# A change to a kernel

A Trainium2 kernel in raw Bass for eight cores. Each change is traced through the code before it is run; then its result is given, and at the end why.

## The inputs

From the reference program:

~~~python
kernel_name = 'mk_conv_preact_d2_conv_nchw1024_ae31a1'
~~~

The reference program's inputs, by name, type and shape, before any split over the cores:

~~~text
x: float32 [128, 1024, 14, 14]
L1_conv_w1: float32 [256, 1024, 1, 1]
L1_conv_w2: float32 [256, 256, 3, 3]
L1_conv_w3: float32 [1024, 256, 1, 1]
L1_conv_g1: float32 [256]
L1_conv_b1: float32 [256]
L1_conv_m1: float32 [256]
L1_conv_v1: float32 [256]
L1_conv_g2: float32 [256]
L1_conv_b2: float32 [256]
L1_conv_m2: float32 [256]
L1_conv_v2: float32 [256]
L1_conv_g3: float32 [1024]
L1_conv_b3: float32 [1024]
L1_conv_m3: float32 [1024]
L1_conv_v3: float32 [1024]
~~~

## The kernel

This version passes the check below. Parts that the changes do not touch are left out, as marked.

~~~python
from contextlib import ExitStack
import concourse.bass as bass
from concourse import mybir
F32 = mybir.dt.float32
F32R = mybir.dt.float32r
ALU = mybir.AluOpType
ACT = mybir.ActivationFunctionType
CORES = 8
P = 128
SIDE = 14
S = SIDE * SIDE
C = 1024
CJ = C // P
MID = 256
MC = MID // P
S1 = S - P
TAPS = 9
POINTS = 4
TILES = SIDE // 2
HALF = TILES * 2 * SIDE
SLOTS = 5
ZB = 4
BANKS = 4
ROW = 2 * SIDE
WARM_UPS = 12, 10
GROUP_PARTS = 4
GN_EPS = 1e-5
BN_EPS = 1e-5
W1, W2, W3 = CJ * MID, MC * TAPS * MID, MC * C
BN_COLS = MC + MC + CJ
BN_LAST = 2 * MC
STAT_PIECES = 4
TO_POINTS = 1, 2, 0, 3
OF_POINTS = 0, 2, 3, 1
CONSTS = S + S1 + P
def build(nc, x, weights, bn, identity, consts, out):
# ... lines 37 to 40 left out
    with ExitStack() as ctx:
        def sb(name, shape, dt=F32):
            return ctx.enter_context(nc.sbuf_tensor(name, shape, dt))
        def sem(name):
            return ctx.enter_context(nc.semaphore(name))
# ... lines 46 to 93 left out
        conv_ps = [ctx.enter_context(nc.psum_tensor(f"conv_ps{b}", [P, 512], F32)) for b in range(BANKS)]
        gram_ps = [ctx.enter_context(nc.psum_tensor(f"gram_ps{s}", [P, 512], F32)) for s in range(2)]
        corner_ps = ctx.enter_context(nc.psum_tensor("corner_ps", [P, 512], F32))
        stat_ps = ctx.enter_context(nc.psum_tensor("stat_ps", [P, 512], F32))
# ... lines 98 to 117 left out
        def fa_of(n):
            return fa_second if n == 1 else fa
        def f_signals(norm, n, half=1):
            if n >= 2:
                return n + 3
            return 2 * n + half + 1 if norm == 0 else n + 2 * half + 1
        def f_js(n, half):
            return slice(half * CJ // 2, (half + 1) * CJ // 2) if n < 2 else slice(0, CJ)
        def centered_ready(norm, n):
            by_scalar, by_vector = centered[norm], centered_by_vector[norm]
            if norm == 0:
                return (by_vector, n) if 1 <= n <= 2 else (by_scalar, 1 if n == 0 else n - 1)
            return (by_vector, n) if n else (by_scalar, 1)
        def corner_of(n):
            return conv_ps[BANKS - 1] if n == 1 else corner_ps
        PRODUCTS = ((0, 0), (0, 1), (1, 0))
        x_loaded = [[sem(f"x_loaded{i}{s}") for s in range(2)] for i in range(SLOTS)]
# ... lines 135 to 194 left out
        def valid(j):
            return 0 <= j < pairs
        def after(eng, s, value):
            if value > 0:
                eng.wait_ge(s, value)
        def bank_of(stage, m):
            return (0, 2, 3, 1)[m % BANKS] if stage == 3 else m
        def uses_of(t, stage, m):
            if stage == 1:
                return 3 * t
            return 3 * t + 1 + m // BANKS if m % BANKS in (0, 3) else 2 * t + m // BANKS
        def points_at(m, point):
            bank = conv_ps[(2 if m == 0 else 0) + (point in (0, 3))]
            half = HALF * (point in (2, 3))
            return bank[:, half:half + HALF]
        block = ctx.enter_context(nc.Block())
        @block.sync
        def _(sp):
            def load(n):
                slot, s = n // 2 % SLOTS, n % 2
                sp.dma_start(x_ring[:, slot, s].rearrange("p j n -> p (j n)"), x_rows[n]
                             ).then_inc(x_loaded[slot][s], 16)
# ... lines 217 to 239 left out
            def store(t, half, parts=2, part=None):
                part = half if part is None else part
                js = slice(part * CJ // parts, (part + 1) * CJ // parts)
                sp.wait_ge(added, CJ * t + js.stop)
                sp.dma_start(out_pairs[t][:, :, js.start * S:js.stop * S],
                             x_ring[:, t % SLOTS, :, js].rearrange("p s j n -> p s (j n)")
                             ).then_inc(stored[half][t % SLOTS], 16)
# ... lines 247 to 263 left out
        def _(pool):
            nc.gpsimd.memset(ones[:, :], 1.0).then_inc(ones_done, 1)
            def u_terms_of(t):
                pool.wait_ge(scale_done[1], t + 1)
                pool.wait_ge(neg_mean_done[1], t + 1)
                after(pool, u_done, 2 * t)
                slot = t % SLOTS
                nc.gpsimd.tensor_tensor(u_scale[:, :], scale[1][:, slot], ones[:, 0:1].to_broadcast([P, 2]), ALU.add)
                nc.gpsimd.tensor_tensor(u_mean[:, :], neg_mean[0][:, slot], neg_mean[1][:, slot], ALU.add
                                        ).then_inc(u_terms, 1)
                pool.wait_ge(u_terms, 2 * t + 1)
                nc.gpsimd.tensor_tensor(u_shift[:, :, :], bn_shift[:, BN_LAST:].unsqueeze(1).to_broadcast([P, 2, CJ]),
                                        u_mean[:, :].unsqueeze(2).to_broadcast([P, 2, CJ]), ALU.subtract
                                        ).then_inc(u_terms, 1)
            def u_of(n):
                pool.wait_ge(u_terms, 2 * (n // 2) + 2)
                pool.wait_ge(f_lo[1], f_signals(1, n))
                at = x_ring[:, n // 2 % SLOTS, n % 2]
                for j in range(CJ):
                    last = nc.gpsimd.tensor_scalar(at[:, j], at[:, j], u_scale[:, n % 2:n % 2 + 1],
                                                   u_shift[:, n % 2, j:j + 1], ALU.mult, ALU.add)
                last.then_inc(u_done, 1)
            def w2_points_of(k):
                if k == 0:
                    pool.wait_ge(w2_loaded, 16)
                else:
                    pool.wait_ge(w2_points, 3)
                for dx in range(3):
# ... lines 292 to 300 left out
            def w2_lo_of():
                k = 1
                pool.wait_ge(w2_hi, k + 1)
                for lo, raw, hi in ((w2_parts[1][:, k, 0:3], w2_raw[:, k], w2_parts[0][:, k, 0:3]),
                                    (w2_parts[1][:, k, 3:4], all_rows[:, k:k + 1], w2_parts[0][:, k, 3:4])):
                    last = nc.gpsimd.tensor_tensor(lo.rearrange("p i d o -> p (i d o)"), raw.rearrange("p i n -> p (i n)"),
                                                   hi.rearrange("p i d o -> p (i d o)").bitcast(F32), ALU.subtract)
                last.then_inc(w2_lo[1], 1)
# ... lines 309 to 350 left out
        def _(act):
            def root_var(n, j):
                act.wait_ge(var_done[n], j + 1)
                nc.scalar.activation(std[n][:, :], var[n][:, :], ACT.Sqrt).then_inc(std_done[n], 1)
            def center(norm, n):
                act.wait_ge(neg_mean_done[norm], n // 2 + 1)
                at = x_ring[:, n // 2 % SLOTS, n % 2]
                nc.scalar.activation(at, at, ACT.Identity, bias=neg_mean[norm][:, n // 2 % SLOTS, n % 2:n % 2 + 1]
                                     ).then_inc(centered[norm], 1)
            def f1_hi_of(n, half=1):
                act.wait_ge(*centered_ready(0, n))
                act.wait_ge(scale_done[0], n // 2 + 1)
                after(act, gram_done, n if n >= 3 else n - 1)
                js = f_js(n, half)
                nc.scalar.activation(fa_of(n)[:, js, 0], x_ring[:, n // 2 % SLOTS, n % 2, js], ACT.Identity,
                                     scale=scale[0][:, n // 2 % SLOTS, n % 2:n % 2 + 1]).then_inc(f_hi[0], 1)
            def f2_hi_of(n, half=1):
                act.wait_ge(*centered_ready(1, n))
                act.wait_ge(scale_done[1], n // 2 + 1)
                if n >= 2:
                    act.wait_ge(filled[bank_of(1, 1)], uses_of(n // 2 - 1, 1, 1) + 1)
                js = f_js(n, half)
                nc.scalar.activation(fb_hi[:, n % 2, js], x_ring[:, n // 2 % SLOTS, n % 2, js], ACT.Identity,
                                     scale=scale[1][:, n // 2 % SLOTS, n % 2:n % 2 + 1]).then_inc(f_hi[1], 1)
            def copy_hl(n):
                act.wait_ge(diag_done, n + 1)
                after(act, clamped, n - 1)
                nc.scalar.activation(hl0[:, n % 2], gram_ps[n % 2][:, S:2 * S], ACT.Copy)
                nc.scalar.activation(hl1[:, n % 2], corner_of(n)[0:S1, S1:S1 + S], ACT.Copy).then_inc(hl_copied, 1)
            def root_d(n):
                s = n % 2
                act.wait_ge(clamped, n + 1)
                nc.scalar.activation(d0[:, s], d0[:, s], ACT.Sqrt, bias=sq0[:, s:s + 1], scale=-1.0)
                nc.scalar.activation(d1[:, s], d1[:, s], ACT.Sqrt, bias=sq1[:, s:s + 1], scale=-1.0
                                     ).then_inc(rooted, 1)
            def square_of_x1(n):
                s = n % 2
                act.wait_ge(x1_done, n + 1)
                after(act, group_summed[1], n // 2)
                after(act, moments_done[1], n)
                nc.scalar.activation(square_dump[:, :, :], x_ring[:, n // 2 % SLOTS, s], ACT.Square,
                                     scale=(CJ * S) ** -0.5, accum_out=moments[1][:, s, 1:2]
                                     ).then_inc(moments_done[1], 1)
            def gain_of(n):
                s = n % 2
                act.wait_ge(m_spread, n + 1)
                after(act, x1_done, n - 1)
                nc.scalar.activation(gain[:, s], gram_ps[s][:, 0:S], ACT.Identity, bias=1.0,
                                     scale=scale[0][:, n // 2 % SLOTS, s:s + 1]).then_inc(gain_done, 1)
            def square1(t, m):
                bank, uses = bank_of(1, m), uses_of(t, 1, m)
                act.wait_ge(filled[bank], uses + 1)
                if t == 0 and m == 0:
                    act.wait_ge(bn_chain, 9)
                    act.wait_ge(h1_edges, 1)
                after(act, v_made, 2 * (t - 1) + m + 1)
                rows = h1[:, m, 1:SIDE + 1].rearrange("p y c -> p (y c)")
                nc.scalar.activation(rows.rearrange("p (n s) -> p s n", s=2),
                                     conv_ps[bank][:, 0:2 * S].rearrange("p (s n) -> p s n", s=2),
                                     ACT.Square, bias=1.0).then_inc(squared[bank], 1)
                act.wait_ge(squared[bank], uses + 1)
                nc.scalar.activation(rows, rows, ACT.Identity, bias=bn_shift[:, m:m + 1],
                                     scale=bn_scale[:, m:m + 1]).then_inc(affine[0], 1)
            def v_hi_of(t, k):
                act.wait_ge(v_made, 2 * t + k + 1)
                after(act, points_03, 2 * t)
                nc.scalar.activation(v_parts[:, k, 0], v_raw[:, k], ACT.Copy).then_inc(v_hi, 1)
            def copy_point_2(t, m):
                act.wait_ge(points_12, 2 * t + m + 1)
                after(act, sums_12, 2 * t + m)
                nc.scalar.activation(point_2[:, :], points_at(m, 2), ACT.Copy).then_inc(point_2_copied, 1)
            def square2(t, m):
                act.wait_ge(rows_done, 2 * t + m + 1)
                nc.scalar.activation(z[:, m], z[:, m], ACT.Square, bias=1.0).then_inc(squared_2, 1)
                act.wait_ge(squared_2, 2 * t + m + 1)
                nc.scalar.activation(z[:, m], z[:, m], ACT.Identity, bias=bn_shift[:, MC + m:MC + m + 1],
                                     scale=bn_scale[:, MC + m:MC + m + 1]).then_inc(affine[1], 1)
            def h_hi_of(t, m):
                act.wait_ge(affine[1], 2 * t + m + 1)
                after(act, filled[bank_of(3, CJ - 1)], uses_of(t - 1, 3, CJ - 1) + 1 if t else 0)
                nc.scalar.activation(h_parts[:, 0, m], z[:, m], ACT.Copy).then_inc(h_hi, 1)
            def square3(t, j):
                bank, uses = bank_of(3, j), uses_of(t, 3, j)
                act.wait_ge(filled[bank], uses + 1)
                if 2 <= j < 4:
                    act.wait_ge(h_lo, 2 * t + j - 1)
                else:
                    after(act, added, CJ * t + j - 3)
                nc.scalar.activation(z[:, (j + 2) % ZB].rearrange("p (s n) -> p s n", s=2),
                                     conv_ps[bank][:, 0:2 * S].rearrange("p (n s) -> p s n", s=2),
                                     ACT.Square, bias=1.0).then_inc(squared[bank], 1)
            def w3_hi_of():
                act.wait_ge(w3_loaded, 16)
                act.wait_ge(gram_done, 2)
                nc.scalar.activation(w3_parts[0].rearrange("p k j o -> p (k j o)"), w3_raw, ACT.Copy
                                     ).then_inc(w3_hi, 1)
            def step(t):
                b, e = valid(t + 1), valid(t + 2)
                n, n_next = 2 * t + 2, 2 * t + 4
                if b:
                    copy_hl(n)
                    f1_hi_of(n + 1)
                square1(t, 0)
                v_hi_of(t, 0)
                square1(t, 1)
                if b:
                    root_d(n)
                v_hi_of(t, 1)
                if b:
                    copy_hl(n + 1)
                if t == 0:
                    w3_hi_of()
                if e:
                    root_var(0, t + 2)
                    center(0, n_next)
                if b:
                    gain_of(n)
                    root_d(n + 1)
                if e:
                    f1_hi_of(n_next)
                if b:
                    square_of_x1(n)
                copy_point_2(t, 0)
                square2(t, 0)
                h_hi_of(t, 0)
                if b:
                    gain_of(n + 1)
                if e:
                    center(0, n_next + 1)
                if b:
                    square_of_x1(n + 1)
                copy_point_2(t, 1)
                square2(t, 1)
                h_hi_of(t, 1)
                if b:
                    root_var(1, t + 1)
                    f2_hi_of(n)
                if not e:
                    square3(t, 0)
                if b:
                    f2_hi_of(n + 1)
                for j in range(0 if e else 1, CJ):
                    square3(t, j)
            def w2_hi_of(k):
                act.wait_ge(w2_points, 3 * k + 3)
                nc.scalar.activation(w2_parts[0][:, k, 0:3].rearrange("p i d o -> p (i d o)"),
                                     w2_raw[:, k].rearrange("p i n -> p (i n)"), ACT.Copy)
                nc.scalar.activation(w2_parts[0][:, k, 3].rearrange("p d o -> p (d o)"), all_rows[:, k], ACT.Copy
                                     ).then_inc(w2_hi, 1)
            act.wait_ge(bn_chain, 1)
            nc.scalar.activation(bn_std[:, :], bn_in[:, 3, :], ACT.Sqrt).then_inc(bn_std_done, 1)
            root_var(0, 0)
            center(0, 0)
            for n in range(2):
                for half in range(2):
                    f1_hi_of(n, half)
            act.wait_ge(w1_loaded, 16)
            nc.scalar.activation(w1_parts[0][:, :, :], w1_raw.rearrange("p (j o) -> p j o", j=CJ), ACT.Copy
                                 ).then_inc(w1_hi, 1)
            copy_hl(0)
            copy_hl(1)
            root_d(0)
            root_d(1)
            gain_of(0)
            gain_of(1)
            w2_hi_of(0)
            square_of_x1(0)
            square_of_x1(1)
            root_var(0, 1)
            root_var(1, 0)
            center(1, 0)
            for half in range(2):
                f2_hi_of(0, half)
                f2_hi_of(1, half)
            f1_hi_of(2)
            w2_hi_of(1)
            center(0, 3)
            for t in range(pairs):
                step(t)
        @block.vector
        def _(dve):
            def batchnorm():
                dve.wait_ge(bn_std_done, 1)
                nc.vector.reciprocal(bn_std[:, :], bn_std[:, :]).then_inc(bn_chain, 1)
                dve.wait_ge(bn_chain, 2)
                nc.vector.tensor_tensor(bn_scale[:, :], bn_in[:, 3, :], bn_std[:, :], ALU.mult).then_inc(bn_chain, 1)
                dve.wait_ge(bn_chain, 3)
                nc.vector.tensor_tensor(bn_scale[:, :], bn_scale[:, :], bn_std[:, :], ALU.mult).then_inc(bn_chain, 1)
                dve.wait_ge(bn_chain, 4)
                nc.vector.tensor_scalar(bn_scale[:, :], bn_scale[:, :], -0.5, 1.5, ALU.mult, ALU.add
                                        ).then_inc(bn_chain, 1)
                dve.wait_ge(bn_chain, 5)
                nc.vector.tensor_tensor(bn_std[:, :], bn_scale[:, :], bn_std[:, :], ALU.mult).then_inc(bn_chain, 1)
                dve.wait_ge(bn_chain, 6)
                nc.vector.tensor_tensor(bn_scale[:, :], bn_in[:, 0, :], bn_std[:, :], ALU.mult).then_inc(bn_chain, 1)
                dve.wait_ge(bn_chain, 7)
                nc.vector.tensor_tensor(bn_shift[:, :], bn_in[:, 2, :], bn_scale[:, :], ALU.mult).then_inc(bn_chain, 1)
                dve.wait_ge(bn_chain, 8)
                nc.vector.tensor_tensor(bn_shift[:, :], bn_in[:, 1, :], bn_shift[:, :], ALU.subtract).then_inc(bn_chain, 1)
            def stat_pieces(n, which=range(STAT_PIECES)):
                slot, s = n // 2 % SLOTS, n % 2
                row = x_ring[:, slot, s].rearrange("p (a j) n -> p a (j n)", a=STAT_PIECES)
                for a in which:
                    if n < 2 and a == 0:
                        dve.wait_ge(x_half_loaded[s], 16)
                    elif a == 0 or n < 2 and a == STAT_PIECES // 2:
                        dve.wait_ge(x_loaded[slot][s], 16 * (n // 2 // SLOTS) + 16)
                    last = nc.vector.bn_stats(pieces[:, s, a, :], row[:, a])
                if which[-1] == STAT_PIECES - 1:
                    last.then_inc(pieces_done, 1)
            def moments_of(j):
                dve.wait_ge(pieces_done, 2 * j + 2)
                for s in range(2):
                    last = nc.vector.bn_aggr(moments[0][:, s, :], pieces[:, s].rearrange("p a e -> p (a e)"))
                last.then_inc(moments_chain, 1)
                dve.wait_ge(moments_chain, 2 * j + 1)
                nc.vector.tensor_tensor(mean_sq[0][:, :], moments[0][:, :, 0], moments[0][:, :, 0], ALU.mult
                                        ).then_inc(moments_chain, 1)
                dve.wait_ge(moments_chain, 2 * j + 2)
                nc.vector.tensor_tensor(moments[0][:, :, 1], moments[0][:, :, 1], mean_sq[0][:, :], ALU.add
                                        ).then_inc(moments_done[0], 1)
            def x1_of(n):
                s = n % 2
                dve.wait_ge(gain_done, n + 1)
                after(dve, group_summed[1], n // 2)
                at = x_ring[:, n // 2 % SLOTS, s]
                nc.vector.tensor_tensor_reduce(out=at, in0=at, in1=gain[:, s].unsqueeze(1).to_broadcast([P, CJ, S]),
                                               scale=1.0, scalar=0.0, op0=ALU.mult, op1=ALU.add,
                                               accum_out=moments[1][:, s, 0:1]).then_inc(x1_done, 1)
            def group_var(n, j):
                dve.wait_ge(group_summed[n], j + 1)
                nc.vector.tensor_copy(group[n][:, :, :].rearrange("p s e -> p (s e)"), stat_ps[:, 4 * n:4 * n + 4]
                                      ).then_inc(var_chain[n], 1)
                dve.wait_ge(var_chain[n], 3 * j + 1)
                share = 1.0 if n == 0 else 1.0 / (CJ * S)
                nc.vector.tensor_scalar(neg_mean[n][:, j % SLOTS], group[n][:, :, 0], -share, None, ALU.mult
                                        ).then_inc(neg_mean_done[n], 1)
                nc.vector.scalar_tensor_tensor(mean_sq[n][:, :], group[n][:, :, 0], share * share, group[n][:, :, 0],
                                               ALU.mult, ALU.mult).then_inc(var_chain[n], 1)
                dve.wait_ge(var_chain[n], 3 * j + 2)
                nc.vector.tensor_tensor(var[n][:, :], group[n][:, :, 1], mean_sq[n][:, :], ALU.subtract
                                        ).then_inc(var_chain[n], 1)
                dve.wait_ge(var_chain[n], 3 * j + 3)
                nc.vector.tensor_scalar(var[n][:, :], var[n][:, :], 0.0, GN_EPS, ALU.max, ALU.add
                                        ).then_inc(var_done[n], 1)
            def scale_of(n, j):
                dve.wait_ge(std_done[n], j + 1)
                nc.vector.reciprocal(rec[n][:, :], std[n][:, :]).then_inc(scale_chain[n], 1)
                dve.wait_ge(scale_chain[n], 4 * j + 1)
                nc.vector.tensor_tensor(mean_sq[n][:, :], var[n][:, :], rec[n][:, :], ALU.mult
                                        ).then_inc(scale_chain[n], 1)
                dve.wait_ge(scale_chain[n], 4 * j + 2)
                nc.vector.tensor_tensor(mean_sq[n][:, :], mean_sq[n][:, :], rec[n][:, :], ALU.mult
                                        ).then_inc(scale_chain[n], 1)
                dve.wait_ge(scale_chain[n], 4 * j + 3)
                nc.vector.tensor_scalar(mean_sq[n][:, :], mean_sq[n][:, :], -0.5, 1.5, ALU.mult, ALU.add
                                        ).then_inc(scale_chain[n], 1)
                dve.wait_ge(scale_chain[n], 4 * j + 4)
                nc.vector.tensor_tensor(scale[n][:, j % SLOTS], mean_sq[n][:, :], rec[n][:, :], ALU.mult
                                        ).then_inc(scale_done[n], 1)
            def f_lo_of(norm, n, half=1):
                slot, s = n // 2 % SLOTS, n % 2
                js = f_js(n, half)
                if norm == 0:
                    hi, lo = fa_of(n)[:, js, 0], fa_of(n)[:, js, 1]
                else:
                    hi, lo = fb_hi[:, s, js], fb_lo[:, s, js]
                dve.wait_ge(f_hi[norm], f_signals(norm, n, half))
                nc.vector.scalar_tensor_tensor(lo, x_ring[:, slot, s, js], scale[norm][:, slot, s:s + 1], hi.bitcast(F32),
                                               ALU.mult, ALU.subtract).then_inc(f_lo[norm], 1)
            def diag_of(n):
                s = n % 2
                dve.wait_ge(gram_done, n + 1)
                after(dve, diag_done, n)
                nc.vector.tensor_tensor_reduce(
                    out=dump0[:, :, :], in0=gram_ps[s][:, 0:2 * S].rearrange("p (a n) -> p a n", a=2)[:, :, 0:P],
                    in1=eye_once_twice[:, :, :].bitcast(F32),
                    scale=1.0, scalar=0.0, op0=ALU.mult, op1=ALU.add, accum_out=sq0[:, s:s + 1])
                nc.vector.tensor_tensor_reduce(
                    out=dump1[:, :, :], in0=corner_of(n)[0:S1, 0:2 * S].rearrange("p (a n) -> p a n", a=2)[:, :, 0:S1],
                    in1=eye_once_twice[0:S1, :, 0:S1].bitcast(F32),
                    scale=1.0, scalar=0.0, op0=ALU.mult, op1=ALU.add, accum_out=sq1[:, s:s + 1]
                    ).then_inc(diag_done, 1)
            def clamp(n):
                s = n % 2
                dve.wait_ge(hl_copied, n + 1)
                dve.wait_ge(rows_added, n + 1)
                nc.vector.tensor_tensor(d0[:, s], gram_ps[s][:, 0:S], hl0[:, s].bitcast(F32), ALU.add)
                nc.vector.tensor_tensor(d1[:, s], corner_of(n)[0:S1, 0:S1], hl1[:, s, P:S].bitcast(F32), ALU.add
                                        ).then_inc(clamp_chain, 1)
                dve.wait_ge(clamp_chain, n + 1)
                nc.vector.tensor_scalar(d0[:, s], d0[:, s], 2.0, sq0[:, s:s + 1], ALU.mult, ALU.min)
                nc.vector.tensor_scalar(d1[:, s], d1[:, s], 2.0, sq1[:, s:s + 1], ALU.mult, ALU.min
                                        ).then_inc(clamped, 1)
            def damp(n):
                s = n % 2
                dve.wait_ge(rooted, n + 1)
                nc.vector.tensor_tensor_reduce(out=d0[:, s], in0=d0[:, s], in1=dist0, scale=1.0, scalar=0.0,
                                               op0=ALU.mult, op1=ALU.add, accum_out=sum0[:, s:s + 1])
                nc.vector.tensor_tensor(d1[:, s], d1[:, s], dist1, ALU.mult).then_inc(damped, 1)
            def new_m(n):
                s = n % 2
                dve.wait_ge(sums_done, n + 1)
                others = gram_ps[s][0:S1, S:S + 1]
                nc.vector.reciprocal(rec0[:, s:s + 1], sum0[:, s:s + 1])
                nc.vector.reciprocal(rec1[:, s:s + 1], others).then_inc(m_chain, 1)
                dve.wait_ge(m_chain, n + 1)
                nc.vector.tensor_scalar(m0[:, s:s + 1], sum0[:, s:s + 1], 1.0 / S, rec0[:, s:s + 1], ALU.mult, ALU.mult)
                nc.vector.tensor_scalar(m1[:, s:s + 1], others, 1.0 / S, rec1[:, s:s + 1], ALU.mult, ALU.mult
                                        ).then_inc(m_done, 1)
            def v_lo_of(t, k):
                dve.wait_ge(v_hi, 2 * t + k + 1)
                nc.vector.tensor_tensor(v_parts[:, k, 1], v_raw[:, k], v_parts[:, k, 0].bitcast(F32), ALU.subtract
                                        ).then_inc(v_lo, 1)
            def rows_of(t, m):
                y = z[:, m].rearrange("p (y two c) -> p two y c", two=2, c=ROW)
                def tiles(ap):
                    return ap.rearrange("p (y c) -> p y c", c=ROW)
                dve.wait_ge(point_2_copied, 2 * t + m + 1)
                nc.vector.tensor_tensor(y[:, 0], tiles(points_at(m, 1)), tiles(point_2[:, :]), ALU.add)
                nc.vector.tensor_tensor(y[:, 1], tiles(points_at(m, 1)), tiles(point_2[:, :]), ALU.subtract
                                        ).then_inc(sums_12, 1)
                dve.wait_ge(sums_12, 2 * t + m + 1)
                dve.wait_ge(points_03, 2 * t + m + 1)
                nc.vector.scalar_tensor_tensor(y[:, 0], y[:, 0], 0.5, tiles(points_at(m, 0)), ALU.mult, ALU.add)
                nc.vector.scalar_tensor_tensor(y[:, 1], y[:, 1], 0.5, tiles(points_at(m, 3)), ALU.mult, ALU.subtract
                                               ).then_inc(rows_done, 1)
            def h_lo_of(t, m):
                dve.wait_ge(h_hi, 2 * t + m + 1)
                nc.vector.tensor_tensor(h_parts[:, 1, m], z[:, m], h_parts[:, 0, m].bitcast(F32),
                                        ALU.subtract).then_inc(h_lo, 1)
            def add_last(t, j):
                if j == 0:
                    dve.wait_ge(u_done, 2 * t + 2)
                dve.wait_ge(squared[bank_of(3, j)], uses_of(t, 3, j) + 1)
                at = x_ring[:, t % SLOTS, :, j]
                nc.vector.scalar_tensor_tensor(at, z[:, (j + 2) % ZB].rearrange("p (s n) -> p s n", s=2),
                                               bn_scale[:, BN_LAST + j:BN_LAST + j + 1], at,
                                               ALU.mult, ALU.add).then_inc(added, 1)
            def step(t):
                b, e = valid(t + 1), valid(t + 2)
                n, n_next = 2 * t + 2, 2 * t + 4
                if b:
                    diag_of(n)
                if e:
                    stat_pieces(n_next)
                if b:
                    f_lo_of(0, n + 1)
                if e:
                    stat_pieces(n_next + 1)
                v_lo_of(t, 0)
                if e:
                    moments_of(t + 2)
                if b:
                    clamp(n)
                    damp(n)
                v_lo_of(t, 1)
                if b:
                    diag_of(n + 1)
                if e:
                    group_var(0, t + 2)
                if b:
                    new_m(n)
                if e:
                    scale_of(0, t + 2)
                if b:
                    clamp(n + 1)
                    damp(n + 1)
                    x1_of(n)
                rows_of(t, 0)
                if b:
                    new_m(n + 1)
                h_lo_of(t, 0)
                if e:
                    f_lo_of(0, n_next)
                if b:
                    x1_of(n + 1)
                rows_of(t, 1)
                if b:
                    group_var(1, t + 1)
                h_lo_of(t, 1)
                if b:
                    center(1, n)
                    scale_of(1, t + 1)
                    center(1, n + 1)
                    f_lo_of(1, n)
                add_last(t, 0)
                if b:
                    f_lo_of(1, n + 1)
                for j in range(1, CJ):
                    add_last(t, j)
            def center(norm, n):
                slot, s = n // 2 % SLOTS, n % 2
                dve.wait_ge(neg_mean_done[norm], n // 2 + 1)
                at = x_ring[:, slot, s]
                nc.vector.tensor_scalar(at, at, neg_mean[norm][:, slot, s:s + 1], None, ALU.add
                                        ).then_inc(centered_by_vector[norm], 1)
            def w2_lo_of():
                k = 0
                dve.wait_ge(w2_hi, k + 1)
                for lo, raw, hi in ((w2_parts[1][:, k, 0:3], w2_raw[:, k], w2_parts[0][:, k, 0:3]),
                                    (w2_parts[1][:, k, 3:4], all_rows[:, k:k + 1], w2_parts[0][:, k, 3:4])):
                    last = nc.vector.tensor_tensor(lo.rearrange("p i d o -> p (i d o)"), raw.rearrange("p i n -> p (i n)"),
                                                   hi.rearrange("p i d o -> p (i d o)").bitcast(F32), ALU.subtract)
                last.then_inc(w2_lo[0], 1)
            dve.wait_ge(bn_loaded, 16)
            nc.vector.tensor_scalar_add(bn_in[:, 3, :], bn_in[:, 3, :], BN_EPS).then_inc(bn_chain, 1)
            batchnorm()
            stat_pieces(0)
            stat_pieces(1)
            moments_of(0)
            group_var(0, 0)
            scale_of(0, 0)
            center(0, 1)
            dve.wait_ge(eye_loaded, 16)
            nc.vector.tensor_copy(eye, eye_raw)
            nc.vector.tensor_scalar(eye_once_twice[:, 1], eye_raw, 2.0, None, ALU.mult)
            nc.vector.tensor_scalar(minus_half_eye[:, :], eye_raw, -0.5, None, ALU.mult).then_inc(eye_done, 1)
            for n in range(2):
                for half in range(2):
                    f_lo_of(0, n, half)
            stat_pieces(2, range(0, 2))
            diag_of(0)
            stat_pieces(2, range(2, 4))
            diag_of(1)
            clamp(0)
            stat_pieces(3, range(0, 1))
            clamp(1)
            dve.wait_ge(const_loaded, 16)
            damp(0)
            stat_pieces(3, range(1, 2))
            damp(1)
            new_m(0)
            new_m(1)
            stat_pieces(3, range(2, 4))
            x1_of(0)
            x1_of(1)
            moments_of(1)
            group_var(0, 1)
            group_var(1, 0)
            center(1, 1)
            scale_of(1, 0)
            scale_of(0, 1)
            center(0, 2)
            for half in range(2):
                f_lo_of(1, 0, half)
                f_lo_of(1, 1, half)
            f_lo_of(0, 2)
            w2_lo_of()
            for t in range(pairs):
                step(t)
        @block.tensor
        def _(pe):
            def gram(n):
                s, f = n % 2, fa_of(n)
                after(pe, gain_done, n - 1)
                for c in range(CJ):
                    if c == 0 or n < 2 and c == CJ // 2:
                        pe.wait_ge(f_lo[0], f_signals(0, n, 2 * c // CJ if n < 2 else 1))
                    nc.tensor.matmul(gram_ps[s][:, 0:2 * S], f[:, c, 0, 0:P], f[:, c].rearrange("p a n -> p (a n)"),
                                     start=c == 0, stop=False, skip_group_check=True)
                after(pe, clamped, n if n >= 3 else n - 1)
                for c in range(CJ):
                    last = nc.tensor.matmul(corner_of(n)[0:S1, 0:S1 + S], f[:, c, 0, P:S],
                                            f[:, c].rearrange("p a n -> p (a n)")[:, P:2 * S],
                                            start=c == 0, stop=False, skip_group_check=True)
                last.then_inc(gram_done, 1)
            def spread_pixels(n, of0, of1, by, start):
                s = n % 2
                nc.tensor.matmul(gram_ps[s][:, 0:P], of0[:, s:s + 1].to_broadcast([P, P]), by, start=start, stop=False,
                                 skip_group_check=True)
                return nc.tensor.matmul(gram_ps[s][:, P:S], of1[:, s:s + 1].to_broadcast([S1, P]), by[0:S1, 0:S1],
                                        start=False, stop=True, skip_group_check=True)
            def add_rows(n):
                s = n % 2
                pe.wait_ge(diag_done, n + 1)
                pe.wait_ge(hl_copied, n + 1)
                nc.tensor.matmul(gram_ps[s][:, 0:P], hl0[:, s, 0:P], eye, start=False, stop=False,
                                 skip_group_check=True)
                nc.tensor.matmul(gram_ps[s][:, P:S], hl1[:, s, 0:P], eye[0:S1, 0:S1], start=False, stop=False,
                                 skip_group_check=True)
                nc.tensor.matmul(corner_of(n)[0:S1, 0:S1], hl1[:, s, P:S], eye[0:S1, 0:S1], start=False, stop=False,
                                 skip_group_check=True)
                spread_pixels(n, sq0, sq1, minus_half_eye[:, :], start=False)
                nc.tensor.matmul(corner_of(n)[0:S1, 0:S1], sq1[:, s:s + 1].to_broadcast([S1, S1]),
                                 minus_half_eye[0:S1, 0:S1], start=False, stop=True, skip_group_check=True
                                 ).then_inc(rows_added, 1)
            def sum_rows(n):
                s = n % 2
                pe.wait_ge(damped, n + 1)
                nc.tensor.matmul(gram_ps[s][0:S1, S:S + 1], d0[:, s, P:S], ones[:, :], start=True, stop=False)
                nc.tensor.matmul(gram_ps[s][0:S1, S:S + 1], d1[:, s], ones[0:S1, :], start=False, stop=True
                                 ).then_inc(sums_done, 1)
            def spread_m(n):
                pe.wait_ge(m_done, n + 1)
                spread_pixels(n, m0, m1, eye.bitcast(F32), start=True).then_inc(m_spread, 1)
            last_summed = []
            def sum_group(n, j):
                pe.wait_ge(moments_done[n], j + 1 if n == 0 else 2 * j + 2)
                if last_summed:
                    norm, pair = last_summed.pop()
                    pe.wait_ge(var_chain[norm], 3 * pair + 1)
                last_summed.append((n, j))
                nc.tensor.matmul(stat_ps[:, 4 * n:4 * n + 4], group_mean,
                                 moments[n][:, :, :].rearrange("p s e -> p (s e)"),
                                 start=True, stop=True).then_inc(group_summed[n], 1)
            def conv1(t, m):
                bank = bank_of(1, m)
                if t == 0 and m == 0:
                    pe.wait_ge(w1_lo, 1)
                after(pe, squared[bank], uses_of(t, 1, m))
                for part in range(2):
                    if m == 0 and (t == 0 or part == 0):
                        pe.wait_ge(f_hi[1], f_signals(1, 2 * t + 1, part if t == 0 else 1))
                    for w in range(2):
                        for j in range(part * CJ // 2, (part + 1) * CJ // 2):
                            nc.tensor.matmul(conv_ps[bank][:, 0:2 * S], w1[w][:, j, m * P:(m + 1) * P], fb[0][:, :, j],
                                             start=(j == 0 and w == 0), stop=False)
                for j in range(CJ):
                    if m == 0 and (j == 0 or t == 0 and j == CJ // 2):
                        pe.wait_ge(f_lo[1], f_signals(1, 2 * t + 1, 2 * j // CJ if t == 0 else 1))
                    last = nc.tensor.matmul(conv_ps[bank][:, 0:2 * S], w1[0][:, j, m * P:(m + 1) * P], fb[1][:, :, j],
                                            start=False, stop=(j == CJ - 1))
                last.then_inc(filled[bank], 1)
            def conv2(t, m, k, points):
                if t == 0 and m == 0 and 1 in points:
                    pe.wait_ge(w2_lo[k], 1)
                if k == 0 and 1 in points:
                    if m == 0:
                        after(pe, squared[bank_of(3, 5)], uses_of(t, 3, 1))
                        after(pe, squared[bank_of(3, 6)], uses_of(t, 3, 2))
                    else:
                        for bank in range(2):
                            pe.wait_ge(squared[bank], uses_of(t, 1, bank) + 1)
                if m == 0 and 1 in points:
                    pe.wait_ge(v_lo, 2 * t + k + 1)
                for point in points:
                    at, of = TO_POINTS.index(point), OF_POINTS.index(point)
                    for dx in (1, 0, 2):
                        left, right = max(1 - dx, 0), SIDE - max(dx - 1, 0)
                        to = points_at(m, point).rearrange("p (y c) -> p y c", c=ROW)[:, :, 2 * left:2 * right]
                        for i, (w, f) in enumerate(PRODUCTS):
                            v = v_parts[:, k, f, at].rearrange("p (y c) -> p y c", c=ROW)
                            last = nc.tensor.matmul(to, w2[w][:, k, of, dx, m * P:(m + 1) * P],
                                                    v[:, :, 2 * (left + dx - 1):2 * (right + dx - 1)],
                                                    start=(k == 0 and point in (1, 0) and dx == 1 and i == 0),
                                                    stop=(k == MC - 1 and dx == 2 and i == 2),
                                                    skip_group_check=True)
                    if k == MC - 1 and point in (2, 3):
                        last.then_inc(points_12 if point == 2 else points_03, 1)
            def conv3(t, j, inputs=range(MC)):
                bank = bank_of(3, j)
                if t == 0 and j == 0 and 0 in inputs:
                    pe.wait_ge(w3_lo, 1)
                if 0 in inputs:
                    if j < BANKS:
                        pe.wait_ge(sums_12 if bank in (0, 2) else rows_done, 2 * t + (2 if bank in (0, 1) else 1))
                    else:
                        pe.wait_ge(squared[bank], uses_of(t, 3, j))
                for k in inputs:
                    if j == 0:
                        pe.wait_ge(h_lo, 2 * t + k + 1)
                    for i, (w, f) in enumerate(PRODUCTS):
                        last = nc.tensor.matmul(conv_ps[bank][:, 0:2 * S], w3[w][:, k, j], h2[f][:, k],
                                                start=(k == 0 and i == 0), stop=(k == MC - 1 and i == 2))
                if MC - 1 in inputs:
                    last.then_inc(filled[bank], 1)
            def warm_up(times):
                for _ in range(times):
                    nc.tensor.matmul(conv_ps[0][:, 0:P], group_mean, group_mean, start=True, stop=True)
            def step(t):
                b, e = valid(t + 1), valid(t + 2)
                n, n_next = 2 * t + 2, 2 * t + 4
                conv1(t, 0)
                if t == 0:
                    gram(n)
                conv1(t, 1)
                if b:
                    add_rows(n)
                    gram(n + 1)
                if e:
                    sum_group(0, t + 2)
                conv2(t, 0, 0, (1, 2))
                if b:
                    sum_rows(n)
                conv2(t, 0, 0, (0, 3))
                if b:
                    spread_m(n)
                    add_rows(n + 1)
                conv2(t, 0, 1, (1, 2))
                conv2(t, 0, 1, (0, 3))
                if b:
                    sum_rows(n + 1)
                conv2(t, 1, 0, (1, 2))
                conv2(t, 1, 1, (1, 2))
                if b:
                    spread_m(n + 1)
                conv2(t, 1, 0, (0, 3))
                if b:
                    sum_group(1, t + 1)
                conv2(t, 1, 1, (0, 3))
                for j in range(BANKS - 1):
                    conv3(t, j, inputs=[0])
                if e:
                    gram(n_next)
                conv3(t, BANKS - 1, inputs=[0])
                for j in range(BANKS):
                    conv3(t, j, inputs=[1])
                for j in range(BANKS, CJ):
                    conv3(t, j)
            pe.wait_ge(group_mean_loaded, 16)
            sum_group(0, 0)
            warm_up(WARM_UPS[0])
            pe.wait_ge(eye_done, 1)
            gram(0)
            gram(1)
            add_rows(0)
            add_rows(1)
            pe.wait_ge(ones_done, 1)
            sum_rows(0)
            sum_rows(1)
            spread_m(0)
            spread_m(1)
            sum_group(0, 1)
            sum_group(1, 0)
            warm_up(WARM_UPS[1])
            for t in range(pairs):
                step(t)
def constants():
    import numpy as np
    at = np.stack(np.meshgrid(np.arange(SIDE), np.arange(SIDE), indexing="ij")).reshape(2, -1)
    d2 = ((at[:, :, None] - at[:, None, :]) ** 2).sum(0).astype(np.float32)
    dist = np.exp(-d2 / np.float32(2.0 * (0.15 * SIDE) ** 2)).astype(np.float32)
    table = np.zeros((P, CONSTS), np.float32)
    table[:, 0:S] = dist[0:P]
    table[0:S1, S:S + S1] = dist[P:, P:]
    p = np.arange(P) // GROUP_PARTS
    table[:, S + S1:] = (p[:, None] == p[None, :]) / np.float32(GROUP_PARTS)
    return table
def laid_out(inputs):
    import numpy as np
    a = {k: np.asarray(v) for k, v in inputs.items()}
    w1 = a["L1_conv_w1"].reshape(MID, P, CJ).transpose(1, 2, 0).reshape(P, W1)
    w2 = a["L1_conv_w2"].reshape(MID, MC, P, TAPS).transpose(2, 1, 3, 0).reshape(P, W2)
    w3 = a["L1_conv_w3"].reshape(P, CJ, MC, P).transpose(3, 2, 1, 0).reshape(P, W3)
    bn = []
    for what in "gbmv":
        cols = [a[f"L1_conv_{what}{i}"].reshape(MC, P).T for i in (1, 2)]
        bn.append(np.concatenate(cols + [a[f"L1_conv_{what}3"].reshape(P, CJ)], axis=1))
    return {
        "x": np.ascontiguousarray(a["x"]),
        "weights": np.ascontiguousarray(np.concatenate([w1, w2, w3], axis=1)),
        "bn": np.ascontiguousarray(np.stack(bn, axis=1)),
        "identity": np.eye(P, dtype=np.float32),
        "consts": constants(),
    }
def kernel(**inputs):
    import numpy as np
    import concourse.bacc as bacc
    from concourse.bass_utils import run_bass_kernel_spmd
    nc = bacc.Bacc("TRN2", target_bir_lowering=False, num_devices=CORES, dynamic_dma_scratch_size=1024)
    whole = laid_out(inputs)
    share = whole["x"].shape[0] // CORES
    shares = [dict(whole, x=whole["x"][c * share:(c + 1) * share]) for c in range(CORES)]
    args = [nc.dram_tensor(n, a.shape, F32, kind="ExternalInput").ap() for n, a in shares[0].items()]
    out = nc.dram_tensor("out", shares[0]["x"].shape, F32, kind="ExternalOutput").ap()
# ... lines 1017 to 1020 left out
~~~

## The check

Each version is built for the chip and then run in the instruction-level simulator with its race detector on. The run must end, and the outputs must be finite and agree with the reference within bounds. A version can fail by a data race, a semaphore race, a deadlock, NaN or inf, wrong values, a read of memory that it has not written, or a refusal by the build. The simulator fills memory that was never written with NaN and refuses most reads of bytes that still belong to an earlier tile.

## Change 1, to the kernel above

~~~diff
--- before.py
+++ after.py
@@ -447,49 +447,54 @@
             def step(t):
                 b, e = valid(t + 1), valid(t + 2)
                 n, n_next = 2 * t + 2, 2 * t + 4
-                if b:
+                square1(t, 0)
+                if b and t == 0:
                     copy_hl(n)
                     f1_hi_of(n + 1)
-                square1(t, 0)
+                if b:
+                    root_d(n)
                 v_hi_of(t, 0)
+                if b:
+                    copy_hl(n + 1)
                 square1(t, 1)
                 if b:
-                    root_d(n)
+                    gain_of(n)
                 v_hi_of(t, 1)
                 if b:
-                    copy_hl(n + 1)
+                    square_of_x1(n)
+                    root_d(n + 1)
+                if e:
+                    root_var(0, t + 2)
                 if t == 0:
                     w3_hi_of()
                 if e:
-                    root_var(0, t + 2)
                     center(0, n_next)
-                if b:
-                    gain_of(n)
-                    root_d(n + 1)
+                copy_point_2(t, 0)
+                if b:
+                    gain_of(n + 1)
                 if e:
                     f1_hi_of(n_next)
-                if b:
-                    square_of_x1(n)
-                copy_point_2(t, 0)
                 square2(t, 0)
                 h_hi_of(t, 0)
                 if b:
-                    gain_of(n + 1)
-                if e:
-                    center(0, n_next + 1)
-                if b:
                     square_of_x1(n + 1)
+                    root_var(1, t + 1)
                 copy_point_2(t, 1)
+                if b:
+                    f2_hi_of(n)
                 square2(t, 1)
                 h_hi_of(t, 1)
                 if b:
-                    root_var(1, t + 1)
-                    f2_hi_of(n)
-                if not e:
-                    square3(t, 0)
-                if b:
                     f2_hi_of(n + 1)
-                for j in range(0 if e else 1, CJ):
+                square3(t, 0)
+                if e:
+                    center(0, n_next + 1)
+                square3(t, 1)
+                square3(t, 2)
+                if e:
+                    f1_hi_of(n_next + 1)
+                    copy_hl(n_next)
+                for j in range(3, CJ):
                     square3(t, j)
             def w2_hi_of(k):
                 act.wait_ge(w2_points, 3 * k + 3)
@@ -690,54 +695,55 @@
             def step(t):
                 b, e = valid(t + 1), valid(t + 2)
                 n, n_next = 2 * t + 2, 2 * t + 4
-                if b:
+                if b and t == 0:
                     diag_of(n)
+                    f_lo_of(0, n + 1)
                 if e:
                     stat_pieces(n_next)
-                if b:
-                    f_lo_of(0, n + 1)
-                if e:
-                    stat_pieces(n_next + 1)
-                v_lo_of(t, 0)
-                if e:
-                    moments_of(t + 2)
                 if b:
                     clamp(n)
                     damp(n)
-                v_lo_of(t, 1)
-                if b:
                     diag_of(n + 1)
                 if e:
-                    group_var(0, t + 2)
+                    stat_pieces(n_next + 1)
                 if b:
                     new_m(n)
-                if e:
-                    scale_of(0, t + 2)
-                if b:
+                v_lo_of(t, 0)
+                if e:
+                    moments_of(t + 2)
+                if b:
+                    x1_of(n)
                     clamp(n + 1)
                     damp(n + 1)
-                    x1_of(n)
+                if e:
+                    group_var(0, t + 2)
+                v_lo_of(t, 1)
+                if e:
+                    scale_of(0, t + 2)
+                if b:
+                    new_m(n + 1)
+                    x1_of(n + 1)
                 rows_of(t, 0)
-                if b:
-                    new_m(n + 1)
+                if e:
+                    f_lo_of(0, n_next)
                 h_lo_of(t, 0)
-                if e:
-                    f_lo_of(0, n_next)
-                if b:
-                    x1_of(n + 1)
-                rows_of(t, 1)
                 if b:
                     group_var(1, t + 1)
-                h_lo_of(t, 1)
-                if b:
                     center(1, n)
                     scale_of(1, t + 1)
                     center(1, n + 1)
                     f_lo_of(1, n)
+                rows_of(t, 1)
+                h_lo_of(t, 1)
+                if e:
+                    diag_of(n_next)
+                if b:
+                    f_lo_of(1, n + 1)
                 add_last(t, 0)
-                if b:
-                    f_lo_of(1, n + 1)
-                for j in range(1, CJ):
+                add_last(t, 1)
+                if e:
+                    f_lo_of(0, n_next + 1)
+                for j in range(2, CJ):
                     add_last(t, j)
             def center(norm, n):
                 slot, s = n // 2 % SLOTS, n % 2
@@ -924,30 +930,30 @@
                 conv1(t, 0)
                 if t == 0:
                     gram(n)
-                conv1(t, 1)
                 if b:
                     add_rows(n)
                     gram(n + 1)
-                if e:
-                    sum_group(0, t + 2)
+                conv1(t, 1)
+                if b:
+                    sum_rows(n)
                 conv2(t, 0, 0, (1, 2))
-                if b:
-                    sum_rows(n)
-                conv2(t, 0, 0, (0, 3))
                 if b:
                     spread_m(n)
                     add_rows(n + 1)
+                if e:
+                    sum_group(0, t + 2)
+                conv2(t, 0, 0, (0, 3))
                 conv2(t, 0, 1, (1, 2))
+                if b:
+                    sum_rows(n + 1)
                 conv2(t, 0, 1, (0, 3))
                 if b:
-                    sum_rows(n + 1)
+                    spread_m(n + 1)
                 conv2(t, 1, 0, (1, 2))
                 conv2(t, 1, 1, (1, 2))
                 if b:
-                    spread_m(n + 1)
+                    sum_group(1, t + 1)
                 conv2(t, 1, 0, (0, 3))
-                if b:
-                    sum_group(1, t + 1)
                 conv2(t, 1, 1, (0, 3))
                 for j in range(BANKS - 1):
                     conv3(t, j, inputs=[0])
~~~

### Trace

1. The diff, hunk by hunk.
   - ACT `step`: `square1(t, 0)` moves first. `copy_hl(n)` and `f1_hi_of(n + 1)` stay only at t = 0; other steps get `copy_hl(n_next)` and `f1_hi_of(n_next + 1)` after `square3(t, 2)` of the step before. `root_d`, `gain_of`, `square_of_x1` and `f2_hi_of(n)` move earlier, and `center(0, n_next + 1)` moves later. Touches hl0/hl1, fa, gain, x_ring, fb_hi.
   - DVE `step`: `diag_of(n)` and `f_lo_of(0, n + 1)` stay at t = 0, with `n_next` versions late in the step. `clamp`, `damp`, `new_m`, `x1_of` and the norm-1 chain move earlier. Touches sq, d, moments, fa lo, fb_lo.
   - PE `step`: `add_rows(n)` and `gram(n + 1)` precede `conv1(t, 1)`. `sum_rows`, `spread_m` and `sum_group` move. Touches gram_ps, corner_ps, stat_ps.

2. Does each counted signal still come out in order?
   - f_hi[0]: four halves, `f1_hi_of(2)` gives 5, then 3, 4, 5 at t = 0 give 6, 7, 8. Step 1 adds 6 and 7, since its first block needs `t == 0`. `f_signals` returns n + 3, which matches; the DVE sequence 3, 4, 5, 6, 7 is the same.
   - `centered_ready(0, n)` for n >= 3 is scalar count n − 1. ACT centers 0, 3, 4, 5, so n = 5 wants 4 and gets 4.
   - diag_done, hl_copied, clamped and rooted run 0, 1, 2, 3, 4 on both sides. At t = pairs − 2, e is false, yet diag and copy for n were made at t − 1, where e was true. With pairs = 2 the t = 0 branch makes them. Each item is made once.

3. Does step 0 open without a cycle? PE runs `conv1(0, 0)`, then `gram(2)`, whose f_lo is from the prologue. ACT `square1(0, 0)` needs filled[0], plus h1_edges, whose producer is left out. DVE `diag_of(2)` needs gram_done 3; `copy_hl(2)` follows. `f1_hi_of(3)` needs gram_done 3. `f_lo_of(0, 3)` follows, so `add_rows(2)` and `gram(3)` can run. `root_d(2)` waits on clamped 3, and DVE `clamp(2)` waits on rows_added 3. No cycle up to here.

4. First half of a middle step, t = 1, n = 4. PE: `conv1(1,0)`, `add_rows(4)` (diag and hl from step 0), then `gram(5)` with f_lo 8, gain_done 4 from step 0, and clamped 5 before the corner.
   - DVE: `clamp(4)`; `damp(4)` needs rooted 5; ACT reaches `root_d(4)` after `square1(1,0)` only. `diag_of(5)` needs gram_done 6, available.
   - `new_m(4)` needs `sum_rows(4)`, which sits after `conv1(1,1)`; that matmul waits for squared[1] of step 0 only.
   - `v_lo_of(1,0)` needs `v_hi_of(1,0)`, ahead of `copy_hl(5)` on ACT. v_made comes from the pool; v_of is left out.
   - `conv2(1,0,0,(1,2))` needs that v_lo; `spread_m(4)` follows, then `add_rows(5)` with hl_copied 6. `gain_of(4)` needs m_spread 5, and `x1_of(4)` needs that gain. `clamp(5)` needs rows_added 6, issued without needing x1. These links go one way.

5. Second half of that step. `root_d(5)` follows `square_of_x1(4)`, whose x1_done 5 is already due. `group_var(0, 3)` needs `sum_group(0, 3)`, behind `add_rows(5)`, with moments ready before `x1_of(4)`. `root_var(0, 3)` on ACT follows `root_d(5)`; `damp(5)` comes before `group_var` on DVE, so this agrees.
   - `v_lo_of(1,1)` releases `conv2(1,0,1,(1,2))`, then `sum_rows(5)`, `new_m(5)`, and `spread_m(5)` after `conv2(1,0,1,(0,3))`.
   - ACT `copy_point_2(1,0)` needs points_12 3, and `gain_of(5)` needs m_spread 6; both exist. `x1_of(5)`, `rows_of(1,0)`, and `f_lo_of(0,6)` follow. `f1_hi_of(6)` needs gram_done 6 and stands before `square2(1,0)`, which needs rows_done. `h_lo_of(1,0)` comes next.
   - `square_of_x1(5)` makes moments_done[1] 6, which is 2j + 2 for j = 2. `sum_group(1,2)` then feeds `group_var(1,2)`, `root_var(1,2)` and `scale_of(1,2)`. ACT goes to `copy_point_2(1,1)` (sums_12 3, from `rows_of(1,0)`) and `f2_hi_of(4)`. `f_lo_of(1,4)` precedes `rows_of(1,1)`, but `f2_hi_of(4)` needs neither. Closed.

6. The end of the step: can the early `diag_of(n_next)` stall h_lo or the adds? `gram(6)` sits after `conv3` j = 0..2 on input 0; those want sums_12 4, sums_12 3, rows_done 3 and h_lo 3, all earlier. At t = 0 w3_lo is made in unprinted code. `gram(6)` wants gain_done 5 and clamped 6, both met. `h_lo_of(1,1)` already stands before `diag_of(6)`, so `conv3` on input 1 follows. `f1_hi_of(7)` needs gram_done 7 and comes after `square3(1,2)`. That square needs h_lo 3 and no add. `f_lo_of(0,7)` follows `add_last(1,1)`, which needs square 1 only. `square3(1,4)` wants added 9, from `add_last(1,0)`. The queues drain.

7. Is anything overwritten early by the prefetch?
   - fa: `f1_hi_of(7)` waits gram_done 7, so `gram(6)` has finished reading.
   - hl slot 0: `copy_hl(6)` waits clamped 5, and `clamp(4)` itself waited rows_added 5.
   - sq slot 0: `diag_of(6)` follows gram_done 7; `gram(6)` waited gain_done 5, which implies `root_d(4)` and `add_rows(4)` finished through rooted, damped, sums_done, m_done and m_spread.
   - gain slot: `after(act, x1_done, n - 1)` covers it.
   - x_ring: `center(0, 7)` waits neg_mean_done, which follows that pair's statistics; `center(1, 4)` follows group_summed, so `square_of_x1(4)` and `square_of_x1(5)` have read.
   - fb_hi: `f2_hi_of` waits `filled[bank_of(1, 1)]` for conv1 of step t, which ends its reads.

8. Can two engines now meet in a PSUM bank? The Trainium skill's PSUM page says two engines in one bank and quadrant collide, reads included. On gram_ps[0], `diag_of(6)` waits gram_done, `copy_hl(6)` waits diag_done, `add_rows(6)` waits hl_copied, and `clamp` waits rows_added. On corner_ps, `gram(7)` waits clamped 7 before its first corner matmul. On stat_ps, `sum_group(0,3)` waits var_chain[1] of the last pair, then `sum_group(1,2)` waits var_chain[0] of pair 3. In conv2, points 1, 2 and points 0, 3 stay in separate banks, and `conv2(t, 1, ...)` still waits both squares of stage 1.

9. Are same-engine dependences still waited on? The Trainium skill's VectorE page warns that the drain does not secure a read after write. `f_lo_of` reads scale through f_hi, whose producer waited scale_done. `center` waits neg_mean_done, `rows_of` waits sums_12, and `clamp` waits clamp_chain. ACT's `copy_hl` writes are consumed elsewhere under hl_copied. No moved block left its wait behind, as waits live inside the functions.

10. The forecast is a pass. The riskiest new access is `diag_of(n_next)` and `copy_hl(n_next)` a step early, closed by `after(pe, gain_done, n - 1)` together with `after(act, clamped, n - 1)`. The remaining doubt lies in the pool order and sync waits that are left out.

Verdict before the run: it passes the check (chance of passing: 85 in 100).

### Result

The version passed the check. It also gave the right result on a Trainium2 chip.

## Why change 1 passed

A near version deadlocked:

~~~text
DeadlockException: Deadlock detected!
simulate(): machine quiescent with 55 timeline(s) still parked — deadlock:
  core 0 I-1620: parked on SemWait { wait: SyncWait { sync_type: semaphore, id: 175, ant_name: Some("rooted"), wait_mode: sem_ge_imm, wait_value: Some(4), wait_reg: None }, receive_overhead_ns: 7 }
  core 0 I-213: parked on SemWait { wait: SyncWait { sync_type: semaphore, id: 134, ant_name: Some("w3_hi_done"), wait_mode: sem_ge_imm, wait_value: Some(1), wait_reg: None }, receive_overhead_ns: 35 }
[cut]
~~~

From that version to this one:

~~~diff
--- before.py
+++ after.py
@@ -460,10 +460,10 @@
                 if b:
                     gain_of(n)
-                if e:
-                    root_var(0, t + 2)
                 v_hi_of(t, 1)
                 if b:
                     square_of_x1(n)
                     root_d(n + 1)
+                if e:
+                    root_var(0, t + 2)
                 if t == 0:
                     w3_hi_of()
~~~

The place where it could most easily have broken is the rank of `root_var(0, t + 2)` against `root_d(n + 1)` on ACT. `root_var` blocks on `var_done[0]`, which `group_var(0, t + 2)` raises on DVE. In the changed DVE step that call stands after `damp(n + 1)`, which waits for `rooted`, raised only by `root_d(n + 1)`. So ACT must issue `root_d(n + 1)` before `root_var`, and the printed order does.

The near version had `root_var` ahead of `v_hi_of(t, 1)` and `root_d(n + 1)`. At t = 0 ACT then waits for `var_done[0]` 3, while `damp(3)` waits for `rooted` 4: a closed cycle. The message shows exactly `rooted` at 4, a value that in the printed code only `damp(3)` asks for. The other parked wait, `w3_hi_done` at 1, likely belongs to a consumer of `w3_hi_of()`, which ACT never reaches; its waiter is not printed. ACT's own parked wait falls in the cut part.

The kernel before the change also had `root_var` ahead of `root_d(n + 1)`, but there DVE ran `group_var(0, t + 2)` before `clamp(n + 1)` and `damp(n + 1)`. The deciding rule comes from the code: a blocking wait holds all later instructions of its own stream.

The trace in hindsight. The forecast was right. Step 5 decided it: "`root_var(0, 3)` on ACT follows `root_d(5)`; `damp(5)` comes before `group_var` on DVE, so this agrees" is the very order that the near version breaks. Steps 3, 4, 6 and 10 rested in part on lines left out: the makers of `h1_edges`, `v_made` and `w3_lo`, and the Pool and sync order. The pass settles those doubts for the tested run in the simulator; the right result on the chip is a separate run that agrees.

To carry over. When calls are reordered on two in-order engines that wait on each other, list for each moved wait what its producer must pass first on the other engine, and check that nothing there needs a signal issued behind the moved wait.
